# A change to a kernel

A Trainium2 kernel in raw Bass. Each change is traced through the code before it is run; then its result is given, and at the end why.

## The inputs

The reference program's inputs, by name, type and shape:

~~~text
x: float32 [4, 512, 512]
ctx_1024: float32 [4, 512, 256]
L0_xattn_in_proj_w: float32 [512, 256]
L0_xattn_conv_w: float32 [512, 4]
L0_xattn_conv_b: float32 [512]
L0_xattn_x_proj_w: float32 [48, 512]
L0_xattn_dt_proj_w: float32 [512, 16]
L0_xattn_dt_proj_b: float32 [512]
L0_xattn_A_log: float32 [512, 16]
L0_xattn_D: float32 [512]
L0_ffn_w1: float32 [2048, 512]
L0_ffn_w2: float32 [512, 2048]
L1_xattn_Wq: float32 [512, 2048]
L1_xattn_Wk: float32 [256, 2048]
L1_xattn_Wv: float32 [256, 2048]
L1_xattn_Wo: float32 [2048, 512]
L1_xattn_gq: float32 [128]
L1_xattn_gk: float32 [128]
L1_ffn_gate: float32 [8, 512]
L1_ffn_expert_bias: float32 [8]
L1_ffn_w1: float32 [8, 256, 512]
L1_ffn_w2: float32 [8, 512, 256]
L1_ffn_w3: float32 [8, 256, 512]
L1_ffn_shared_w1: float32 [256, 512]
L1_ffn_shared_w2: float32 [512, 256]
L1_ffn_shared_w3: float32 [256, 512]
~~~

## The kernel

This version passes the check below. Parts that the changes do not touch are left out, as marked.

~~~python
import concourse.bass as bass
from concourse import mybir
from contextlib import ExitStack
F32 = mybir.dt.float32
BF16 = mybir.dt.bfloat16
ALU = mybir.AluOpType
ACT = mybir.ActivationFunctionType
AX = mybir.AxisListType
RMAX = bass.bass_isa.ReduceOp.max
P = 128
B, L, DM = 4, 512, 512
NT = L // P
NC = DM // P
CD = 256
CC = CD // P
DI, DS, DC, DR = 512, 16, 4, 16
EC = DI // P
HID = 2048
HG, HK = HID // 512, HID // P
H, D = 16, 128
GH = 2
NG = H // GH
GW = GH * D
# ... lines 24 to 31 left out
TC = 8
# ... lines 33 to 39 stand in the diff
FIRST = [("A", 0), ("A", 1), ("CV", 0), ("CV", 1), ("B", 0), ("C", 0), ("TERN", 0)]
LAST = [s for s in ORDER if s[0] not in ("A", "CV", "B", "C")]
def offsets(order):
    at, out = {"px": 0, "py": 0}, {}
# ... lines 44 to 46 left out
    assert all(n % 2 == 0 for n in at.values())
    return out, {r: n // 2 for r, n in at.items()}
HALF_START = {"px": 3, "py": 0}
# ... lines 50 to 59 stand in the diff
    ctx = ExitStack()
    with ctx:
        def sb(name, shape, dt=F32):
            return ctx.enter_context(nc.sbuf_tensor(name, shape, dt))
        def sem(name):
            return ctx.enter_context(nc.semaphore(name))
# ... lines 66 to 72 stand in the diff
        ones = sb("ones", [P, P])
        tri = sb("tri", [P, E_, E_])
        minus_half = sb("minus_half", [P, 8])
        minus_magic = sb("minus_magic", [P, 1])
        eps = sb("eps", [P, 1])
# ... lines 78 to 86 left out
        kgain = sb("kgain", [P, 1])
# ... lines 88 to 95 left out
        xc = sb("xc", [P, NT, DM])
        xnT = sb("xnT", [P, NC, L])
        ctx_att = sb("ctx_att", [P, CC, L])
# ... lines 99 to 115 left out
        oT = sb("oT", [P, GH, L])
        ftmp = oT[:]
        v_sb = sb("v_sb", [P, NT, GW])
        xqT = v_sb[:].rearrange("p t w -> p (t w)").bitcast(BF16).rearrange("p (c q) -> p c q", c=NC)
        qk_raw = sb("qk_raw", [P, 2, NT, GW])
        qraw = qk_raw[:, 0]
# ... lines 122 to 125 left out
        hqm = qkT[:].rearrange("p j h q -> p (j h q)")
# ... lines 127 to 133 stand in the diff
        w_abs = qk_raw[:].rearrange("p j t w -> p (j t w)")
# ... lines 135 to 140 left out
        wk = sb("wk", [P, CC, GW])
        wq = sb("wq", [P, NC, GW])
        wv = sb("wv", [P, CC, GW])
        wo = sb("wo", [P, GH, DM])
        rden = sb("rden", [P, GH, NT])
        den = sb("den", [P, GH, NT])
# ... lines 147 to 157 stand in the diff
        ln_r = sb("ln_r", [P, 4, NT])
# ... lines 159 to 179 left out
        px = [ctx.enter_context(nc.psum_tensor(f"px{i}", [P, 512], F32)) for i in range(2)]
        pp = [ctx.enter_context(nc.psum_tensor(f"pp{i}", [P, 512], F32)) for i in range(2)]
        ps = [ctx.enter_context(nc.psum_tensor(f"ps{i}", [P, 512], F32)) for i in range(2)]
# ... lines 183 to 197 left out
        gain_step = sem("gain_step")
# ... lines 199 to 203 left out
        ctx_att_in = sem("ctx_att_in")
        px_full = [sem("px_full0"), sem("px_full1")]
        px_drained = [sem("px_drained0"), sem("px_drained1")]
# ... lines 207 to 219 left out
        hc_done = [sem("hc_done0"), sem("hc_done1")]
# ... lines 221 to 231 left out
        wk_in, wq_in, wv_in, wo_in = sem("wk_in"), sem("wq_in"), sem("wv_in"), sem("wo_in")
        pp_full = [sem("pp_full0"), sem("pp_full1")]
        pp_drained = [sem("pp_drained0"), sem("pp_drained1")]
# ... lines 235 to 245 stand in the diff
        q_scaled = sem("q_scaled")
        ds_step = [sem("ds_step0"), sem("ds_step1")]
        rden_done = sem("rden_done")
        po_full = sem("po_full")
# ... lines 250 to 269 left out
        def at(turn_, seg, j):
            halves, off = turn_
            banks, full, drained = rings[RING[seg[0]]]
            use = off[seg] + j
            return banks[use % 2][:], full[use % 2], drained[use % 2], halves[RING[seg[0]]] + use // 2 + 1
        def wait_drained(eng, turn_, seg, js):
            for j in js:
                _, _, drained, n = at(turn_, seg, j)
                eng.wait_ge(drained, n)
        def units_before(b):
# ... lines 280 to 299 stand in the diff
        def bc_of(s, g, i):
            if s is FIRST_SCAN:
# ... lines 302 to 304 left out
        def tern_at(j, i, q):
            use = OFF_FIRST[("TERN", 0)] + 5 * i + q
            return use % 2, HALF_START["px"] + 5 * j + use // 2 + 1
# ... lines 308 to 314 stand in the diff
        def for_batches(eng, turn):
            with eng.Fori(0, B - 1) as b:
# ... lines 317 to 331 left out
        def _(sp):
# ... lines 333 to 356 left out
            def bc_load(dst, in_, n):
                src = bc_dram.rearrange("(w n) l -> n w l", w=2)[n].rearrange("(o w) l -> o w l", o=1)
                sp.dma_start(dst, src.broadcast_to((P, 2, L))).then_inc(in_, 16)
            def w_load(which, g):
                name, dst, s, chunk = {"k": ("Wk", wk, wk_in, CC), "q": ("Wq", wq, wq_in, NC), "v": ("Wv", wv, wv_in, CC)}[which]
                src = dram[name].rearrange("(c p) w -> p c w", p=P)
# ... lines 363 to 391 stand in the diff
            def w_stage(r, i, which):
                if which == 1:
                    src = dram["w1"].rearrange("(r t p) d -> r p t d", t=4, p=P)[r]
                else:
                    src = dram["w2"].rearrange("(r t p) d -> r p t d", t=1, p=P)[r - HG]
                sp.dma_start(stage[i].rearrange("p (t d) -> p t d", t=4 if which == 1 else 1), src).then_inc(stage_in[i], 16)
# ... lines 398 to 403 left out
            bc_store(0, before_turns)
# ... lines 405 to 442 stand in the diff
                def group(g, nxt):
                    G = b * NG + g
                    bank, n = pp_at(G, units_after(b), "Q", 1)
                    sp.wait_ge(pp_full[bank], n)
                    if nxt is not None:
# ... lines 448 to 462 stand in the diff
                        bc_load(bc[:, i], bc_in[i], g * GH + GH + i)
                if not scan:
                    sp.wait_ge(x2_done, NT * B)
                    sp.wait_ge(x3_stored, 16 * B)
# ... lines 467 to 495 left out
        def _(pool):
# ... lines 497 to 516 left out
            def rstd(kind, call):
                pool.wait_ge(ln_step, 10 * call + 9)
                nc.gpsimd.tensor_tensor(ln_r[:, kind], ln_ve[:, kind], minus_half[:, 0:NT], ALU.pow).then_inc(ln_pow, 1)
# ... lines 520 to 532 stand in the diff
                rstd(1, 3 * b + 1)
# ... lines 534 to 540 stand in the diff
                        pool.wait_ge(full, n)
                    nc.gpsimd.dma_start(s_w1, dram["s_w1T"].rearrange("(c p) m -> p c m", p=P)).then_inc(mw_in, 16)
                def expert_load(e):
                    for dst, name in ((m_w1, "m_w1T"), (m_w3, "m_w3T"), (m_w2, "m_w2T")):
                        src = dram[name].rearrange("e (c p) m -> e p c m", p=P)
                        nc.gpsimd.dma_start(dst[:, e], src[e]).then_inc(mw_in, 16)
                def group(g):
                    G = b * NG + g
# ... lines 549 to 560 left out
        def _(act):
# ... lines 562 to 566 left out
            def scan_silu(s, turn_, part_):
                for e in range(*CV_PARTS[part_]):
                    bank, full, drained, n = at(turn_, ("CV", part_), e - CV_PARTS[part_][0])
                    act.wait_ge(full, n)
                    nc.scalar.activation(u[:, e], bank, ACT.Silu, bias=conv_b[:, e:e + 1]).then_inc(drained, 1)
# ... lines 572 to 597 left out
            def decay(s, g, i):
                S = s * NG + g
                if is_first(g):
                    act.wait_ge(sp_step, 4 * s + 3)
                act.wait_ge(scan_done[i], 4 * S + 4)
                for e in range(EC):
                    nc.scalar.activation(dA[i][:, e], delta[:, e], ACT.Exp, scale=a_neg[:, e, bass.ds(g * GH + i, 1)]).then_inc(exp_done[i], 1)
# ... lines 605 to 620 left out
            def w_out(j, i, which):
# ... lines 622 to 628 left out
                for q in range(4):
                    bank, n = tern_at(j, i, q + 1)
                    act.wait_ge(px_full[bank], n)
                    if which == 1:
                        dst, src = w1t[:, q, bass.ds(r * 512, 512)], px[bank][:]
                    else:
# ... lines 635 to 680 stand in the diff
                scan_silu(0, before_turns, part_)
# ... lines 682 to 688 left out
            for i in range(GH):
                decay(0, 0, i)
# ... lines 691 to 705 stand in the diff
                turn_ = turn_of(b, off)
                def rounded(seg, j, dst):
                    bank, full, drained, n = at(turn_, seg, j)
                    act.wait_ge(full, n)
                    nc.scalar.activation(dst, bank.rearrange("p (c q) -> p c q", c=4), ACT.Identity, bias=minus_magic[:, 0:1]).then_inc(drained, 1)
                def gelu(k):
                    wait_drained(act, turn_, ("F1", k), range(2, 4))
                    nc.scalar.activation(hbuf[:, k % 2], hbuf[:, k % 2], ACT.Gelu_apprx_tanh).then_inc(gelu_done, 1)
# ... lines 714 to 730 stand in the diff
                    scan_silu(b + 1, turn_, 1)
                gelu(0)
                gelu(1)
# ... lines 734 to 740 stand in the diff
                    scan_c(b + 1, turn_)
# ... lines 742 to 765 stand in the diff
                        for i in range(2):
                            for h in range(GH):
                                k = 2 * j + i
                                nc.scalar.activation(qraw[:, k, h * D:(h + 1) * D], pp[bank][:, i * GW + h * D:i * GW + (h + 1) * D], ACT.Square,
                                                     accum_out=ss[:, h * NT + k:h * NT + k + 1]).then_inc(sq_done, 1)
# ... lines 771 to 797 left out
                    def denominators_out(h):
                        act.wait_ge(rden_done, G * GH + h + 1)
                        bank, n = d_at(turn_, g, h)
                        act.wait_ge(px_full[bank], n)
                        nc.scalar.activation(den[:, h], px[bank][:, 0:NT], ACT.Copy).then_inc(px_drained[bank], 1)
                    def decays(i):
                        if scan:
# ... lines 805 to 813 stand in the diff
                        squares(0)
# ... lines 815 to 820 stand in the diff
                    if is_first(g):
                        act.wait_ge(rms_k_done, b + 2)
# ... lines 823 to 861 left out
        def _(dve):
# ... lines 863 to 869 stand in the diff
            V.tensor_tensor(kgain[:], gains[:, 0:1], gains[:, 1:2], ALU.mult).then_inc(gain_step, 1)
            dve.wait_ge(gain_step, 1)
            V.scalar_tensor_tensor(gains[:, 2:3], kgain[:], -1.0, kgain[:], ALU.mult, ALU.max).then_inc(gain_step, 1)
            dve.wait_ge(gain_step, 2)
            V.tensor_scalar(kgain[:], kgain[:], SCALE, None, ALU.mult).then_inc(gain_step, 1)
# ... lines 875 to 916 left out
            def scans(s, g, i):
                S = s * NG + g
                for e in range(EC):
                    if e == 0:
                        dve.wait_ge(dbu_done[i], S + 1)
                    dve.wait_ge(exp_done[i], 4 * S + e + 1)
                    V.tensor_tensor_scan(hb[i][:, e], dA[i][:, e], hb[i][:, e], 0.0, ALU.mult, ALU.add).then_inc(scan_done[i], 1)
# ... lines 924 to 1001 left out
            def turn(b, off, scan):
# ... lines 1003 to 1075 left out
                normalized(2, xc, apn)
                if scan:
                    softplus_end(b + 1)
# ... lines 1079 to 1088 stand in the diff
                        e = (G * GH + h) * NT
                        dve.wait_ge(p_exp, e + 2)
                        V.tensor_tensor(dsum[:, h], pT[:, h, 0], pT[:, h, 1], ALU.add).then_inc(ds_step[h], 1)
                        for k in range(2, NT):
                            dve.wait_ge(p_exp, e + k + 1)
                            dve.wait_ge(ds_step[h], G * (NT - 1) + k - 1)
                            V.tensor_tensor(dsum[:, h], dsum[:, h], pT[:, h, k], ALU.add).then_inc(ds_step[h], 1)
                    def recip(h):
                        bank, n = d_at(turn_, g, h)
# ... lines 1098 to 1105 stand in the diff
                            times_b(b + 1, g, 0)
                            scans(b + 1, g, 0)
# ... lines 1108 to 1111 left out
                    else:
                        if scan:
                            times_b(b + 1, g, 0)
# ... lines 1115 to 1125 stand in the diff
                    key_sums(G, 1)
# ... lines 1127 to 1202 left out
        def _(pe):
            def mm(out, lhsT, rhs, first, last, **kw):
                return nc.tensor.matmul(out, lhsT, rhs, start=first, stop=last, **kw)
# ... lines 1206 to 1260 left out
            def w_turned(j, i, which):
# ... lines 1262 to 1269 left out
                for q in range(4):
                    bank, n = tern_at(j, i, q + 1)
                    pe.wait_ge(px_drained[bank], n - 1)
                    for k in range(4):
                        at = k * DM + q * P if which == 1 else (4 * q + k) * P
                        out = px[bank][:, k * P:(k + 1) * P]
                        mm(out, w_plus[i][:, at:at + P], ident_bf[:], True, False)
                        m = mm(out, w_minus[i][:, at:at + P], minus_bf[:], False, True)
                    m.then_inc(px_full[bank], 1)
# ... lines 1279 to 1310 stand in the diff
            def turn(b, off, scan):
                turn_ = turn_of(b, off)
# ... lines 1313 to 1350 left out
                def ffn1_with_turned(k, k_turned):
                    ffn2_turned(k_turned, range(0, 2))
# ... lines 1353 to 1369 stand in the diff
                    scan_conv(b + 1, turn_, 1)
                ffn1(1)
# ... lines 1372 to 1389 stand in the diff
                        bank, full = use(turn_, ("AP", 0), k)
                        for c in range(NC):
                            m = nc.tensor.transpose(bank[:, c * P:(c + 1) * P], xn[:, k, c * P:(c + 1) * P], ident[:])
                        m.then_inc(full, 1)
                    wait_drained(pe, turn_, ("AP", 0), range(2, 4))
                def pp_use(G, kind, j):
                    bank, n = pp_at(G, units_after(b), kind, j)
                    pe.wait_ge(pp_drained[bank], n)
                    return bank
                def out_proj(g, k0, h):
                    G = b * NG + g
# ... lines 1401 to 1409 stand in the diff
                        pe.wait_ge(wq_in, 16 * G + 16)
                        bank = pp_use(G, "Q", j)
                        for i in range(2):
                            k = 2 * j + i
# ... lines 1414 to 1419 stand in the diff
                        for k in range(NT):
                            m = nc.tensor.transpose(pp[bank][:, k * P:(k + 1) * P], qraw[:, k, h * D:(h + 1) * D], ident[:])
                        m.then_inc(pp_full[bank], 1)
# ... lines 1423 to 1428 stand in the diff
                        if use >= 2:
# ... lines 1430 to 1436 stand in the diff
                            m.then_inc(po_full, 1)
                    def denominators(h):
                        pe.wait_ge(ds_step[h], (G + 1) * (NT - 1))
                        bank, n = d_at(turn_, g, h)
                        pe.wait_ge(px_drained[bank], n - 1)
                        for k in range(NT):
                            m = mm(px[bank][:, k:k + 1], dsum[:, h, k * P:(k + 1) * P], ones[:, 0:1], True, True)
                        m.then_inc(px_full[bank], 1)
                    if is_first(g):
# ... lines 1446 to 1459 stand in the diff
                    scores(0, 2)
# ... lines 1461 to 1553 left out
                xt_turned(0, 0, k)
# ... lines 1555 to 1561 stand in the diff
# ... lines 1562 to 1589 left out
~~~

## The check

Each version is built for the chip and then run in the instruction-level simulator with its race detector on. The run must end, and the outputs must be finite and agree with the reference within bounds. A version can fail by a data race, a semaphore race, a deadlock, NaN or inf, wrong values, a read of memory that it has not written, or a refusal by the build. The simulator fills memory that was never written with NaN and refuses most reads of bytes that still belong to an earlier tile. The race detector takes semaphore waits and drains, with what follows from them, as order. Queue order serves between TensorE's matmuls and transposes, except in the row-tile case below; on another engine it does not order a compute instruction's write after an earlier compute instruction's read, whatever the distance. It also counts as data races, when nothing orders them, two engines on one PSUM bank and 32-partition quadrant, reads included; two matmuls from different row tiles of one tiling mode into one bank and quadrant; and two Pool instructions in which different Q7 cores both read or both write the same 16 partitions, the cores being counted from each operand's start partition. A wait on an engine's compute instruction covers its earlier compute instructions. Most reads of SBUF or PSUM bytes last written under another tensor's name are refused, padding included.

## Change 1, to the kernel above

~~~diff
--- before.py
+++ after.py
@@ -33,7 +33,7 @@
 assert TC == NG == 2 * HG
 RING = {"F1": "px", "F2": "px", "W": "px", "POST": "px", "TERN": "px",
         "A": "py", "CV": "py", "XQ": "py", "B": "py", "F2T": "py", "C": "py", "AP": "py"}
-SEG_SIZE = {"A": 2, "XQ": 4, "F1": 4, "B": 2, "F2T": 4, "F2": 1, "C": 4, "AP": 4, "W": NG * (NT * GH + GH), "POST": 4, "TERN": 5 * TC}
+SEG_SIZE = {"A": 2, "XQ": 4, "F1": 4, "B": 2, "F2T": 4, "F2": 1, "C": 4, "AP": 4, "W": NG * (3 * 2 + GH), "POST": 4, "TERN": 5 * TC}
 CV_PARTS = [(0, 3), (3, EC)]
 ORDER = [("A", 0), ("POST", 0), ("A", 1), ("CV", 0), ("XQ", 0), ("F1", 0), ("CV", 1), ("F1", 1), ("B", 0), ("F2T", 0), ("F1", 2),
          ("F2", 0), ("C", 0), ("F2T", 1), ("F1", 3), ("F2", 1), ("F2T", 2), ("F2", 2), ("F2T", 3), ("F2", 3), ("AP", 0), ("W", 0)]
@@ -50,10 +50,12 @@
 OFF_FIRST, HALF_FIRST = offsets(FIRST)
 OFF_LOOP, HALF_LOOP = offsets(ORDER)
 OFF_LAST, HALF_LAST = offsets(LAST)
-U_FIRST, U_TURN = 12, 4
 U_ALL = B * NG
-KV_OFF = {"K": 0, "V": 2, "KT": 4}
-KV_HALF = 3
+U_TURN = 2
+G_FIRST = NG - U_TURN
+U_FIRST = G_FIRST * (B - 1)
+K_OFF = {"KT": 0, "SS": 2}
+K_HALF = 2
 PP_OFF = {"Q": 0, "QT": 2}
 PP_HALF = 2
 def program(nc, t):
@@ -66,7 +68,6 @@
         bc_dram = nc.dram_tensor("bc_dram", (2 * DS, L), F32).ap()
         x3_dram = nc.dram_tensor("x3_dram", (B, L, DM), F32).ap()
         kt_dram = nc.dram_tensor("kt_dram", (U_ALL, P, GH, L), F32).ap()
-        v_dram = nc.dram_tensor("v_dram", (U_ALL, P, NT, GW), F32).ap()
         ident = sb("ident", [P, P])
         ident_bf = sb("ident_bf", [P, P], BF16)
         minus_bf = sb("minus_bf", [P, P], BF16)
@@ -127,7 +128,7 @@
         qkT_bf = hqm.bitcast(BF16)
         dsum = sb("dsum", [P, 2, L])
         ctx_ssm = dsum
-        kraw = dsum[:].rearrange("p s q -> p (s q)").rearrange("p (t w) -> p t w", t=NT)
+        k_sq = dsum
         stage = [hbuf[:, i] for i in range(2)]
         w_plus = [qkT_bf[:, 0:HID], oT[:].rearrange("p h q -> p (h q)").bitcast(BF16)]
         w_minus = [qkT_bf[:, HID:2 * HID], xqT.rearrange("p c q -> p (c q)")]
@@ -147,11 +148,11 @@
         ss = sb("ss", [P, GH * NT])
         ssv = sb("ssv", [P, GH * NT])
         rms = sb("rms", [P, GH * NT])
-        ss_k = sb("ss_k", [P, GH * NT])
         ssv_k = sb("ssv_k", [P, U_ALL * GH * NT])
         rms_k = sb("rms_k", [P, U_ALL * GH * NT])
-        stages_first = (wo[:, :, :], wq[:, :, :])
-        stages_turn = (xnT[:, 0:GH, :], xnT[:, GH:2 * GH, :].rearrange("p c q -> p (c q)").rearrange("p (t w) -> p t w", t=NT))
+        k_stage_first = [wo[:, :, :], wq[:].rearrange("p c w -> p (c w)").rearrange("p (h q) -> p h q", h=GH)]
+        k_stage_turn = [xnT[:, 0:GH, :], xnT[:, GH:2 * GH, :]]
+        k_stage_end = qraw.rearrange("p t w -> p (t w)").rearrange("p (h q) -> p h q", h=GH)
         ln_st = sb("ln_st", [P, 4, NT, 6])
         ln_mv = sb("ln_mv", [P, 4, NT, 2])
         ln_ve = sb("ln_ve", [P, 4, NT])
@@ -235,11 +236,13 @@
         ps_full = [sem("ps_full0"), sem("ps_full1")]
         p_exp = sem("p_exp")
         sq_done = sem("sq_done")
-        kt_in, v_in = sem("kt_in"), sem("v_in")
-        k_stored, v_stored = sem("k_stored"), sem("v_stored")
-        k_rows = sem("k_rows")
+        kt_in = sem("kt_in")
+        k_stored = [sem("k_stored0"), sem("k_stored1")]
         k_squares = sem("k_squares")
-        k_means = sem("k_means")
+        v_full = [sem("v_full0"), sem("v_full1")]
+        v_out = [sem("v_out0"), sem("v_out1")]
+        o2_full = [sem("o2_full0"), sem("o2_full1")]
+        o2_added = [sem("o2_added0"), sem("o2_added1")]
         rms_k_done = sem("rms_k_done")
         ssv_done = sem("ssv_done")
         rms_done = sem("rms_done")
@@ -280,20 +283,28 @@
             return b * U_TURN + U_FIRST
         def units_after(b):
             return U_ALL if isinstance(b, int) and b == B - 1 else b * U_TURN + (U_FIRST + U_TURN)
-        def kv_at(U, groups, kind, j):
-            use = KV_OFF[kind] + j
-            return use % 2, U * KV_HALF + groups * PP_HALF + use // 2 + 1
+        def k_at(U, groups, kind, j):
+            use = K_OFF[kind] + j
+            return use % 2, U * K_HALF + groups * PP_HALF + use // 2 + 1
         def pp_at(G, units, kind, j):
             use = PP_OFF[kind] + j
-            return use % 2, units * KV_HALF + G * PP_HALF + use // 2 + 1
-        W_HALF = NT // 2 * GH + 1
+            return use % 2, units * K_HALF + G * PP_HALF + use // 2 + 1
+        W_HALF = 4
         def w_at(turn_, g, k, h):
             halves, off = turn_
-            assert off[("W", 0)] % 2 == 0
-            return k % 2, halves["px"] + off[("W", 0)] // 2 + g * W_HALF + 1 + k // 2 * GH + h + 1
+            assert off[("W", 0)] % 2 == 0 and (k < 2 or h == GH - 1)
+            return k % 2, halves["px"] + off[("W", 0)] // 2 + g * W_HALF + 1 + k // 2 + h + 1
         def d_at(turn_, g, h):
             halves, off = turn_
             return h, halves["px"] + off[("W", 0)] // 2 + g * W_HALF + 1
+        def unit_at(b, i):
+            if isinstance(b, int) and b == B - 1:
+                return units_before(b) + i, b * NG + i
+            return units_before(b) + i, b * NG + (G_FIRST + i)
+        def stored_before(b, i):
+            return b * (U_TURN // 2) + (U_FIRST // 2 + i // 2)
+        def stored_after(b):
+            return U_ALL // 2 if isinstance(b, int) and b == B - 1 else b * (U_TURN // 2) + (U_FIRST + U_TURN) // 2
         def turn_of(b, off):
             return {r: HALF_START[r] + HALF_FIRST[r] + b * HALF_LOOP[r] for r in rings}, off
         before_turns = (HALF_START, OFF_FIRST)
@@ -308,7 +319,7 @@
         block = ctx.enter_context(nc.Block())
         dram = t
         def round_units(r):
-            return [3 * (r // 2)] if r % 2 == 0 else [3 * (r // 2) + 1, 3 * (r // 2) + 2]
+            return [(n, n // G_FIRST * NG + n % G_FIRST) for n in ((0, 1, 2), (3, 4), (5, 6), (7, 8), (9, 10), (11, 12), (13, 14), (15, 16, 17))[r]]
         def each_batch(turn):
             for b in range(B):
                 turn(b, OFF_LOOP if b < B - 1 else OFF_LAST, b < B - 1)
@@ -363,29 +374,19 @@
                 sp.dma_start(dst[:], src[:, :, bass.ds(g * GW, GW)]).then_inc(s, 16)
             def ctx_load(b):
                 sp.dma_start(ctx_att[:], dram["ctxT"][b].rearrange("(c p) l -> p c l", p=P)).then_inc(ctx_att_in, 16)
-            def kv_dma(U, groups, stages, ctx_next=None):
-                bank, n = kv_at(U, groups, "K", 1)
-                sp.wait_ge(pp_full[bank], n)
-                if U + 1 < U_ALL:
-                    w_load("k", (U + 1) % NG)
-                bank, n = kv_at(U, groups, "V", 1)
-                sp.wait_ge(pp_full[bank], n)
-                if U + 1 < U_ALL:
-                    w_load("v", (U + 1) % NG)
+            def k_dma(n, G, groups, stage, g_next, ctx_next=None):
+                bank, at_ = k_at(n, groups, "KT", 1)
+                sp.wait_ge(pp_full[bank], at_)
+                if g_next is not None:
+                    w_load("k", g_next)
                 if ctx_next is not None:
                     ctx_load(ctx_next)
-                for j in range(2):
-                    bank, n = kv_at(U, groups, "V", j)
-                    sp.wait_ge(pp_drained[bank], n + 1)
-                sp.dma_start(v_dram[U], stages[1]).then_inc(v_stored, 16)
                 for h in range(GH):
-                    bank, n = kv_at(U, groups, "KT", h)
-                    sp.wait_ge(pp_drained[bank], n + 1)
-                sp.dma_start(kt_dram[U], stages[0]).then_inc(k_stored, 16)
-            def kv_load(G):
+                    bank, at_ = k_at(n, groups, "KT", h)
+                    sp.wait_ge(pp_drained[bank], at_ + 1)
+                sp.dma_start(kt_dram[G], stage).then_inc(k_stored[n % 2], 16)
+            def kt_load(G):
                 sp.dma_start(kT, kt_dram[G]).then_inc(kt_in, 16)
-            def v_load(G):
-                sp.dma_start(v_sb[:], v_dram[G]).then_inc(v_in, 16)
             def wo_load(g):
                 src = dram["Wo"].rearrange("(g h p) d -> g p h d", h=GH, p=P)
                 sp.dma_start(wo[:], src[g]).then_inc(wo_in, 16)
@@ -405,38 +406,39 @@
             for i in range(GH):
                 bc_load(bc_first[1][:, i], bc_odd_in[i], GH + i)
             ctx_load(0)
-            for w in "kv":
-                w_load(w, 0)
+            w_load("k", 0)
+            w_load("v", 0)
             for r in range(TC):
-                for U in round_units(r):
-                    kv_dma(U, 0, stages_first, 1 if U == NG - 1 or U == U_FIRST - 1 else None)
+                for n, G in round_units(r):
+                    ends = n % G_FIRST == G_FIRST - 1
+                    k_dma(n, G, 0, k_stage_first[n % 2], G_FIRST if n == U_FIRST - 1 else (n + 1) % G_FIRST,
+                          (G // NG + 1) % (B - 1) if ends else None)
                 if r + 2 < TC:
                     for i in range(GH):
                         sp.wait_ge(hc_done[i], r + 2)
                         bc_load(bc_first[r % 2][:, i], (bc_odd_in if r % 2 else bc_in)[i], (r + 2) * GH + i)
                     sp.wait_ge(stage_used[r % 2], r // 2 + 1)
                     w_stage(r + 2, r % 2, 1 if r + 2 < HG else 2)
-            sp.wait_ge(k_stored, 16 * U_FIRST)
+            for i in range(2):
+                sp.wait_ge(k_stored[i], 16 * (U_FIRST // 2))
             wo_load(0)
-            sp.wait_ge(v_stored, 16 * U_FIRST)
             w_load("q", 0)
             def x3_load(b, par):
                 sp.dma_start(x3[par][:], x3_dram[b].rearrange("(t p) d -> p t d", p=P)).then_inc(x3_in[par], 16)
             def turn(b, off, scan):
                 turn_ = turn_of(b, off)
-                units = range(units_before(b), units_after(b))
-                for U in units:
-                    kv_dma(U, b * NG, stages_turn, (b + 4) // 2 if scan and U == units[-1] else None)
-                    if scan and U == units[0]:
+                count = U_TURN if scan else NG
+                for i in range(count):
+                    n, G = unit_at(b, i)
+                    g_next = (G_FIRST + 1 if i == 0 else 0 if b == B - 2 else G_FIRST) if scan else i + 1 if i + 1 < count else None
+                    k_dma(n, G, b * NG, k_stage_end if i == count - 1 else k_stage_turn[i % 2], g_next)
+                    if scan and i == 0:
                         bc_store(b + 1, turn_)
-                sp.wait_ge(k_stored, 16 * units_after(b))
-                sp.wait_ge(v_stored, 16 * units_after(b))
+                for i in range(2):
+                    sp.wait_ge(k_stored[i], 16 * stored_after(b))
                 _, full, _, n = at(turn_, ("F2T", NT - 1), 3)
                 sp.wait_ge(full, n)
-                kv_load(b * NG)
-                _, full, _, n = at(turn_, ("F1", NT - 1), HG - 1)
-                sp.wait_ge(full, n)
-                v_load(b * NG)
+                kt_load(b * NG)
                 if scan:
                     sp.wait_ge(x2_done, NT * b + NT)
                     sp.dma_start(xs[:], dram["x"][b + 1].rearrange("(t p) d -> p t d", p=P)).then_inc(x_in, 16)
@@ -448,15 +450,18 @@
                         w_load("q", nxt)
                     elif not scan:
                         sp.dma_start(s_w3, dram["s_w3T"].rearrange("(c p) m -> p c m", p=P)).then_inc(sw_in, 16)
+                    sp.wait_ge(v_full[1], G + 1)
+                    if nxt is not None:
+                        w_load("v", nxt)
                     if not is_first(g):
                         bank, n = w_at(turn_, g - 1, NT - 1, GH - 1)
                         sp.wait_ge(px_full[bank], n)
                         wo_load(g)
                     if not (isinstance(g, int) and g == NG - 1):
                         sp.wait_ge(ps_full[1], (G + 1) * (GH * NT // 2))
-                        kv_load(G + 1)
-                        sp.wait_ge(po_full, (G + 1) * GH)
-                        v_load(G + 1)
+                        kt_load(G + 1)
+                    elif scan:
+                        ctx_load(b + 1)
                 def next_bc(g):
                     for i in range(GH):
                         sp.wait_ge(hc_done[i], (b + 1) * NG + g + 2)
@@ -520,13 +525,22 @@
             def row_rms(G):
                 pool.wait_ge(ssv_done, G + 1)
                 nc.gpsimd.tensor_tensor(rms[:], ssv[:], minus_half[:, 0:NT * GH], ALU.pow).then_inc(rms_done, 1)
-            def key_rms(first, end):
-                pool.wait_ge(k_means, end)
-                at = slice(first * GH * NT, end * GH * NT)
-                nc.gpsimd.tensor_tensor(rms_k[:, at], ssv_k[:, at], minus_half[:, 0:1].broadcast_to((P, (end - first) * GH * NT)),
-                                        ALU.pow).then_inc(rms_k_done, 1)
+            def key_rms(b, end, groups, cols):
+                for h in range(GH):
+                    bank, n = k_at(end - 1, groups, "SS", h)
+                    pool.wait_ge(pp_drained[bank], n + 1)
+                dst, src = cols(rms_k), cols(ssv_k)
+                half = minus_half[:, 0:1].rearrange("p (o n) -> p o n", o=1).broadcast_to(tuple(src.shape))
+                nc.gpsimd.tensor_tensor(dst, src, half, ALU.pow).then_inc(rms_k_done, 1)
+            def first_columns(t):
+                return t[:, 0:(B - 1) * NG * GH * NT].rearrange("p (b n) -> p b n", b=B - 1)[:, :, 0:G_FIRST * GH * NT]
+            def turn_columns(b):
+                def cols(t):
+                    first = 0 if b == B - 1 else G_FIRST
+                    return t[:].rearrange("p (b n) -> p b n", b=B)[:, b:b + 1, first * GH * NT:NG * GH * NT]
+                return cols
             rstd(0, 0)
-            key_rms(0, U_FIRST)
+            key_rms(0, U_FIRST, 0, first_columns)
             def turn(b, off, scan):
                 if scan:
                     diagonals(b + 1)
@@ -534,7 +548,7 @@
                 rstd(2, 3 * b + 2)
                 if scan:
                     log_error(b + 1)
-                key_rms(units_before(b), units_after(b))
+                key_rms(b, units_after(b), b * NG, turn_columns(b))
                 if not scan:
                     for i in range(2, 4):
                         _, full, _, n = at(turn_of(B - 1, OFF_LAST), ("POST", 0), i)
@@ -635,46 +649,24 @@
                         dst = w2t[:, 4 * q:4 * q + 4, bass.ds((r - HG) * P, P)]
                         src = px[bank][:].rearrange("p (k d) -> p k d", k=4)
                     nc.scalar.activation(dst, src, ACT.Copy).then_inc(px_drained[bank], 1)
-            def kv_out(U, groups, stages):
-                first = isinstance(U, int) and U == 0
-                for j in range(2):
-                    bank, n = kv_at(U, groups, "K", j)
-                    act.wait_ge(pp_full[bank], n)
-                    nc.scalar.activation(kraw[:, 2 * j:2 * j + 2, :].rearrange("p t w -> p (t w)"), pp[bank][:], ACT.Copy).then_inc(k_rows, 1)
-                    act.wait_ge(k_rows, U * 2 + j + 1)
-                    if j == 0 and not first:
-                        act.wait_ge(k_means, U)
-                    for i in range(2):
-                        for h in range(GH):
-                            k = 2 * j + i
-                            slot = pp[bank][:, i * GW + h * D:i * GW + (h + 1) * D]
-                            m = nc.scalar.activation(slot, slot, ACT.Square, accum_out=ss_k[:, h * NT + k:h * NT + k + 1])
-                            if i * GH + h < 3:
-                                m.then_inc(k_squares, 1)
-                            else:
-                                m.then_inc(pp_drained[bank], 1)
-                act.wait_ge(k_squares, U * 6 + 6)
-                for j in range(2):
-                    bank, n = kv_at(U, groups, "K", j)
-                    act.wait_ge(pp_drained[bank], n + 1)
-                if first:
+            def k_out(n, G, groups, stage, par, stored):
+                start = isinstance(n, int) and n == 0
+                for h in range(GH):
+                    bank, at_ = k_at(n, groups, "KT", h)
+                    act.wait_ge(pp_full[bank], at_)
+                    nc.scalar.activation(k_sq[:, h], pp[bank][:], ACT.Square).then_inc(k_squares, 1)
+                    if start:
+                        act.wait_ge(gain_step, 3)
+                    if h == 0 and not (isinstance(n, int) and n < 2):
+                        act.wait_ge(k_stored[par], stored * 16)
+                    nc.scalar.activation(stage[:, h], pp[bank][:], ACT.Copy, scale=kgain[:, 0:1]).then_inc(pp_drained[bank], 1)
+                if start:
                     act.wait_ge(const_set, 4)
-                nc.scalar.activation(ssv_k[:, bass.ds(U * (GH * NT), GH * NT)], ss_k[:], ACT.Identity, bias=eps[:, 0:1],
-                                     scale=1.0 / D).then_inc(k_means, 1)
-                for j in range(2):
-                    bank, n = kv_at(U, groups, "V", j)
-                    act.wait_ge(pp_full[bank], n)
-                    if j == 0 and not first:
-                        act.wait_ge(v_stored, U * 16)
-                    nc.scalar.activation(stages[1][:, 2 * j:2 * j + 2, :].rearrange("p t w -> p (t w)"), pp[bank][:], ACT.Copy).then_inc(pp_drained[bank], 1)
                 for h in range(GH):
-                    bank, n = kv_at(U, groups, "KT", h)
-                    act.wait_ge(pp_full[bank], n)
-                    if first:
-                        act.wait_ge(gain_step, 3)
-                    elif h == 0:
-                        act.wait_ge(k_stored, U * 16)
-                    nc.scalar.activation(stages[0][:, h], pp[bank][:], ACT.Copy, scale=kgain[:, 0:1]).then_inc(pp_drained[bank], 1)
+                    bank, at_ = k_at(n, groups, "SS", h)
+                    act.wait_ge(pp_full[bank], at_)
+                    nc.scalar.activation(ssv_k[:, bass.ds(G * (GH * NT) + h * NT, NT)], pp[bank][:, 0:NT], ACT.Identity, bias=eps[:, 0:1],
+                                         scale=1.0 / D).then_inc(pp_drained[bank], 1)
             scan_a(0, before_turns)
             act.wait_ge(const_in, 16 * 15)
             for part_ in range(2):
@@ -691,15 +683,11 @@
             d_times_u(0)
             for r in range(TC):
                 j, odd, which = r // 2, r % 2, 1 if r < HG else 2
-                units = round_units(r)
                 w_sums(j, odd, which)
-                kv_out(units[0], 0, stages_first)
-                if r + 1 < TC:
-                    decay(0, r + 1, 0)
-                for U in units[1:]:
-                    kv_out(U, 0, stages_first)
-                if r + 1 < TC:
-                    decay(0, r + 1, 1)
+                for i, (n, G) in enumerate(round_units(r)):
+                    k_out(n, G, 0, k_stage_first[n % 2], n % 2, n // 2)
+                    if i < GH and r + 1 < TC:
+                        decay(0, r + 1, i)
                 w_out(j, odd, which)
             gate_silu(0, 0)
             def turn(b, off, scan):
@@ -714,17 +702,18 @@
                 def hq_out(k):
                     for j in range(4):
                         rounded(("F2T", k), j, hqT[:, k % 2, 4 * j:4 * j + 4, :])
-                U0 = units_before(b)
-                def kv_outs(first, end):
+                count = U_TURN if scan else NG
+                def k_outs(first, end):
                     for i in range(first, end):
-                        kv_out(U0 + i, b * NG, stages_turn)
+                        k_out(*unit_at(b, i), b * NG, k_stage_end if i == count - 1 else k_stage_turn[i % 2], i % 2, stored_before(b, i))
                 if scan:
                     act.dma_start(ctx_ssm[:], dram["ctxT"][b + 1].rearrange("(c p) l -> p c l", p=P)).then_inc(ctx_ssm_in, 16)
                     scan_a(b + 1, turn_)
-                    scan_silu(b + 1, turn_, 0)
                 for i in range(GH):
                     act.wait_ge(hc_done[i], b * NG + (NG + 1))
-                kv_outs(0, 1 if scan else 2)
+                k_outs(0, 1 if scan else 2)
+                if scan:
+                    scan_silu(b + 1, turn_, 0)
                 for k in range(NT):
                     rounded(("XQ", 0), k, xqT[:, :, k * P:(k + 1) * P])
                 if scan:
@@ -734,7 +723,7 @@
                 if scan:
                     scan_b(b + 1, turn_)
                 else:
-                    kv_outs(2, 3)
+                    k_outs(2, 3)
                 hq_out(0)
                 gelu(2)
                 if scan:
@@ -742,24 +731,30 @@
                 hq_out(1)
                 gelu(3)
                 hq_out(2)
-                kv_outs(*((1, 2) if scan else (3, 5)))
+                if not scan:
+                    k_outs(3, 5)
                 if scan:
                     softplus_abs(turn_)
                 hq_out(3)
-                kv_outs(*((2, 3) if scan else (5, 7)))
+                if not scan:
+                    k_outs(5, 7)
                 if scan:
                     softplus_exp(b + 1)
                     softplus_ln(b + 1)
-                kv_outs(*((3, 4) if scan else (7, 8)))
+                k_outs(count - 1, count)
                 def xn_out():
-                    act.wait_ge(k_stored, units_after(b) * 16)
-                    act.wait_ge(v_stored, units_after(b) * 16)
+                    act.wait_ge(k_stored[0], stored_after(b) * 16)
+                    act.wait_ge(k_stored[1], stored_after(b) * 16 - 16)
                     for k in range(NT):
                         bank, full, drained, n = at(turn_, ("AP", 0), k)
                         act.wait_ge(full, n)
                         nc.scalar.activation(xnT[:, :, k * P:(k + 1) * P], bank.rearrange("p (c q) -> p c q", c=NC), ACT.Copy).then_inc(drained, 1)
                 def group(g):
                     G = b * NG + g
+                    def v_rows_out():
+                        for j in range(2):
+                            act.wait_ge(v_full[j], G + 1)
+                            nc.scalar.activation(v_sb[:, 2 * j:2 * j + 2, :].rearrange("p t w -> p (t w)"), ps[j][:], ACT.Copy).then_inc(v_out[j], 1)
                     def squares(j):
                         bank, n = pp_at(G, units_after(b), "Q", j)
                         act.wait_ge(pp_full[bank], n)
@@ -805,9 +800,11 @@
                             decay(b + 1, g, i)
                     if is_first(g):
                         xn_out()
+                        act.wait_ge(k_stored[1], stored_after(b) * 16)
                         squares(0)
                         squares(1)
                         mean_squares()
+                        v_rows_out()
                         decays(0)
                     else:
                         decays(0)
@@ -815,6 +812,7 @@
                         decays(1)
                         squares(1)
                         mean_squares()
+                        v_rows_out()
                     q_out()
                     for h in range(GH):
                         qT_out(h)
@@ -863,7 +861,7 @@
             for s, n in ((px_full[0], HALF_START["px"]), (px_full[1], HALF_START["px"]), (px_drained[0], HALF_START["px"]),
                          (px_drained[1], HALF_START["px"]), (pp_drained[0], 1), (pp_drained[1], 1), (scan_done[0], 4), (scan_done[1], 4), (y_added, 2),
                          (x3_stored, 16), (xo_done, 1), (out_stored[0], 16), (out_stored[1], 16), (silu_done, 1), (hid_done, 2), (abs_done, 1),
-                         (hc_done[0], 1), (hc_done[1], 1), (rden_done, GH)):
+                         (hc_done[0], 1), (hc_done[1], 1), (rden_done, GH), (o2_added[0], 1), (o2_added[1], 1)):
                 dve.sem_inc(s, n)
             V = nc.vector
             dve.wait_ge(const_in, 16 * 15)
@@ -1079,10 +1077,17 @@
                 def add_out(g, k0, h):
                     dve.wait_ge(rden_done, (b * NG + g) * GH + GH + h + 1)
                     for k in range(k0, k0 + 2):
-                        bank, n = w_at(turn_, g, k, h)
-                        dve.wait_ge(px_full[bank], n)
-                        V.scalar_tensor_tensor(xc[:, k], px[bank][:], rden[:, h, k:k + 1], xc[:, k],
-                                               ALU.mult, ALU.add).then_inc(px_drained[bank], 1)
+                        if k0 and h == 0:
+                            dve.wait_ge(o2_full[k % 2], b * NG + g + 1)
+                            V.scalar_tensor_tensor(xc[:, k], ps[k % 2][:], rden[:, h, k:k + 1], xc[:, k],
+                                                   ALU.mult, ALU.add).then_inc(o2_added[k % 2], 1)
+                        else:
+                            if k0:
+                                dve.wait_ge(o2_added[k % 2], b * NG + g + 2)
+                            bank, n = w_at(turn_, g, k, h)
+                            dve.wait_ge(px_full[bank], n)
+                            V.scalar_tensor_tensor(xc[:, k], px[bank][:], rden[:, h, k:k + 1], xc[:, k],
+                                                   ALU.mult, ALU.add).then_inc(px_drained[bank], 1)
                 def group(g):
                     G = b * NG + g
                     def key_sums(G, h):
@@ -1098,8 +1103,11 @@
                         dve.wait_ge(px_drained[bank], n)
                         if not is_first(g):
                             for k in range(2, NT):
-                                w_bank, n = w_at(turn_, g - 1, k, h)
-                                dve.wait_ge(px_drained[w_bank], n)
+                                if h == 0:
+                                    dve.wait_ge(o2_added[k % 2], G + 1)
+                                else:
+                                    w_bank, n = w_at(turn_, g - 1, k, h)
+                                    dve.wait_ge(px_drained[w_bank], n)
                         V.reciprocal(rden[:, h], den[:, h]).then_inc(rden_done, 1)
                     if is_first(g):
                         if scan:
@@ -1115,11 +1123,10 @@
                         add_out(g - 1, 0, 0)
                         if scan:
                             times_b(b + 1, g, 1)
+                            scans(b + 1, g, 0)
                         add_out(g - 1, 0, 1)
                         add_out(g - 1, 2, 0)
                         add_out(g - 1, 2, 1)
-                        if scan:
-                            scans(b + 1, g, 0)
                         key_sums(G, 0)
                         if scan:
                             scans(b + 1, g, 1)
@@ -1279,32 +1286,25 @@
             pe.wait_ge(ud_done, EC)
             for e in range(EC):
                 mm(y_first[e][:], ident[:], u[:, e], True, True)
-            def kv_rows(U, groups, kind, j, w):
-                bank, n = kv_at(U, groups, kind, j)
-                pe.wait_ge(pp_drained[bank], n)
-                for i in range(2):
-                    k = 2 * j + i
+            def k_unit(n, groups, loads):
+                pe.wait_ge(ctx_att_in, loads * 16)
+                pe.wait_ge(wk_in, n * 16 + 16)
+                for h in range(GH):
+                    bank, at_ = k_at(n, groups, "KT", h)
+                    pe.wait_ge(pp_drained[bank], at_)
                     for c in range(CC):
-                        m = mm(pp[bank][:, i * GW:(i + 1) * GW], ctx_att[:, c, k * P:(k + 1) * P], w[:, c], c == 0, c == CC - 1)
-                m.then_inc(pp_full[bank], 1)
-            def kv(U, groups, loads):
-                pe.wait_ge(ctx_att_in, loads * 16)
-                pe.wait_ge(wk_in, U * 16 + 16)
-                for j in range(2):
-                    kv_rows(U, groups, "K", j, wk)
-                pe.wait_ge(wv_in, U * 16 + 16)
-                for j in range(2):
-                    kv_rows(U, groups, "V", j, wv)
-                pe.wait_ge(k_rows, U * 2 + 2)
+                        m = mm(pp[bank][:], wk[:, c, h * D:(h + 1) * D], ctx_att[:, c], c == 0, c == CC - 1)
+                    m.then_inc(pp_full[bank], 1)
                 for h in range(GH):
-                    bank, n = kv_at(U, groups, "KT", h)
-                    pe.wait_ge(pp_drained[bank], n)
+                    bank, at_ = k_at(n, groups, "SS", h)
+                    pe.wait_ge(pp_drained[bank], at_)
+                    pe.wait_ge(k_squares, n * GH + h + 1)
                     for k in range(NT):
-                        m = nc.tensor.transpose(pp[bank][:, k * P:(k + 1) * P], kraw[:, k, h * D:(h + 1) * D], ident[:])
+                        m = mm(pp[bank][:, k:k + 1], k_sq[:, h, k * P:(k + 1) * P], ones[:, 0:1], True, True)
                     m.then_inc(pp_full[bank], 1)
             for r in range(TC):
-                for U in round_units(r):
-                    kv(U, 0, U // NG + 1)
+                for n, G in round_units(r):
+                    k_unit(n, 0, G // NG + 1)
                 for i in range(GH):
                     y_sum(r, i)
                 w_turned(r // 2, r % 2, 1 if r < HG else 2)
@@ -1353,17 +1353,21 @@
                     ffn1(k, range(0, 2))
                     ffn2_turned(k_turned, range(2, 4))
                     ffn1(k, range(2, 4))
-                U0 = units_before(b)
-                def kvs(first, end):
+                count = U_TURN if scan else NG
+                def ks(first, end):
                     for i in range(first, end):
-                        kv(U0 + i, b * NG, b + 3)
+                        k_unit(unit_at(b, i)[0], b * NG, b + B)
+                for i in range(2):
+                    pe.wait_ge(o2_added[i], b * NG + 1)
                 if scan:
                     scan_a(b + 1, turn_, 0)
                     scan_a(b + 1, turn_, 1)
+                    ks(0, 1)
                 scan_end(b, turn_)
                 if scan:
                     scan_conv(b + 1, turn_, 0)
-                kvs(0, 1 if scan else 2)
+                else:
+                    ks(0, 2)
                 in_quant()
                 ffn1(0)
                 if scan:
@@ -1372,18 +1376,20 @@
                 if scan:
                     scan_b(b + 1, turn_)
                 else:
-                    kvs(2, 3)
+                    ks(2, 3)
                 ffn1_with_turned(2, 0)
                 ffn2(0, 0, 4)
                 if scan:
                     scan_c(b + 1, turn_)
                 ffn1_with_turned(3, 1)
                 ffn2_with_turned(1)
-                kvs(*((1, 2) if scan else (3, 5)))
+                if not scan:
+                    ks(3, 5)
                 ffn2_with_turned(2)
-                kvs(*((2, 3) if scan else (5, 7)))
+                if not scan:
+                    ks(5, 7)
                 ffn2(3, 0, 4)
-                kvs(*((3, 4) if scan else (7, 8)))
+                ks(count - 1, count)
                 def xn_turned():
                     for k in range(NT):
                         pe.wait_ge(apn, NT * b + k + 1)
@@ -1401,9 +1407,12 @@
                     pe.wait_ge(wo_in, 16 * G + 16)
                     pe.wait_ge(o_copied, G * GH + h + 1)
                     for k in range(k0, k0 + 2):
-                        bank, n = w_at(turn_, g, k, h)
-                        pe.wait_ge(px_drained[bank], n - 1)
-                        mm(px[bank][:], oT[:, h, k * P:(k + 1) * P], wo[:, h], True, True).then_inc(px_full[bank], 1)
+                        if k0 and h == 0:
+                            mm(ps[k % 2][:], oT[:, h, k * P:(k + 1) * P], wo[:, h], True, True).then_inc(o2_full[k % 2], 1)
+                        else:
+                            bank, n = w_at(turn_, g, k, h)
+                            pe.wait_ge(px_drained[bank], n - 1)
+                            mm(px[bank][:], oT[:, h, k * P:(k + 1) * P], wo[:, h], True, True).then_inc(px_full[bank], 1)
                 def group(g):
                     G = b * NG + g
                     def q_rows(j):
@@ -1414,6 +1423,14 @@
                             for c in range(NC):
                                 m = mm(pp[bank][:, i * GW:(i + 1) * GW], xnT[:, c, k * P:(k + 1) * P], wq[:, c], c == 0, c == NC - 1)
                         m.then_inc(pp_full[bank], 1)
+                    def v_rows(j):
+                        pe.wait_ge(ctx_att_in, b * 16 + 16 * B)
+                        pe.wait_ge(wv_in, G * 16 + 16)
+                        for i in range(2):
+                            k = 2 * j + i
+                            for c in range(CC):
+                                m = mm(ps[j][:, i * GW:(i + 1) * GW], ctx_att[:, c, k * P:(k + 1) * P], wv[:, c], c == 0, c == CC - 1)
+                        m.then_inc(v_full[j], 1)
                     def q_turned(h):
                         pe.wait_ge(q_scaled, G * (NT * GH - 2) + NT + 2 * h)
                         bank = pp_use(G, "QT", h)
@@ -1423,6 +1440,8 @@
                     def scores(h, k):
                         if k == 0:
                             pe.wait_ge(kt_in, G * 16 + 16)
+                            pe.wait_ge(o2_added[0], G + 1)
+                            pe.wait_ge(o2_added[1], G + 1)
                             bank, n = pp_at(G, units_after(b), "QT", h)
                             pe.wait_ge(pp_drained[bank], n + 1)
                         use = h * NT + k
@@ -1430,7 +1449,8 @@
                             pe.wait_ge(p_exp, G * (GH * NT) + use - 1)
                         mm(ps[use % 2][:], kT[:, h, k * P:(k + 1) * P], qT[:, h], True, True).then_inc(ps_full[use % 2], 1)
                     def values(h, k):
-                        pe.wait_ge(v_in, G * 16 + 16)
+                        for j in range(2):
+                            pe.wait_ge(v_out[j], G + 1)
                         pe.wait_ge(p_exp, G * (GH * NT) + h * NT + k + 1)
                         m = mm(o_bank[h][:], v_sb[:, k, h * D:(h + 1) * D], pT[:, h, k], k == 0, k == NT - 1)
                         if k == NT - 1:
@@ -1446,14 +1466,21 @@
                         xn_turned()
                         q_rows(0)
                         q_rows(1)
+                        v_rows(0)
+                        v_rows(1)
+                        q_turned(0)
                     else:
                         q_rows(0)
                         out_proj(g - 1, 0, 0)
                         q_rows(1)
+                        v_rows(0)
+                        v_rows(1)
                         out_proj(g - 1, 0, 1)
+                        for j in range(2):
+                            pe.wait_ge(v_out[j], G + 1)
                         out_proj(g - 1, 2, 0)
+                        q_turned(0)
                         out_proj(g - 1, 2, 1)
-                    q_turned(0)
                     q_turned(1)
                     scores(0, 0)
                     scores(0, 1)
@@ -1555,7 +1582,8 @@
             pe.wait_ge(mw_in, 16 * (3 * E_ + 1))
             pe.wait_ge(sw_in, 32)
             for i in range(2):
-                pe.wait_ge(pp_drained[i], B * NG * (KV_HALF + PP_HALF) + 1)
+                pe.wait_ge(pp_drained[i], B * NG * (K_HALF + PP_HALF) + 1)
+                pe.wait_ge(o2_added[i], B * NG + 1)
                 pe.wait_ge(px_drained[i], turn_of(B - 1, OFF_LAST)[0]["px"] + HALF_LAST["px"])
             for_pairs(pe, batch)
 def kernel(**inputs):
~~~

### Trace

1. Diff, in order.
 - SEG_SIZE["W"] becomes 8*(3*2+2) = 64.
 - The constants become U_TURN 2, G_FIRST 6, U_FIRST 18, K_OFF/K_HALF.
 - v_dram, ss_k and kraw go. k_sq aliases dsum, and stages k_stage_first, k_stage_turn and k_stage_end come in.
 - Semaphores: k_stored is split in two, v_full, v_out, o2_full and o2_added come in, and v_in, v_stored, k_rows and k_means go.
 - Helpers k_at, w_at, unit_at, stored_* and round_units change.
 - SP: k_dma, kt_load, one ctx load and one wv load per group.
 - Pool: key_rms over 3-D column views.
 - ACT: k_out, v_rows_out, new orders.
 - DVE: add_out takes k=2,3 at h=0 from ps, scans(.,0) moves up, and o2_added is seeded with 1.
 - PE: k_unit, v_rows into ps, half of out_proj into ps, q_turned(0) earlier.

2. Unit numbering. The first phase has rounds of 3,2,2,2,2,2,2,3 = 18 units, with G = n//6*8 + n%6: n=0→0, n=6→8, n=17→21. Turn b<3 has n = 18+2b+i and G = 8b+6+i. Turn 3 has n = 24..31 and G = 24..31. Each of the 32 groups comes once, and U_ALL = 32.

3. Weights and context. Unit n waits `wk_in, n*16+16`. One load precedes the loop and each k_dma adds one, after pp_full of KT h=1, when wk has been read. The groups loaded are 0..5 three times, then 6 and 7 per turn, and 0 at b=2 before turn 3's 0..7. ctx loads are 0, then 1 (n=5), 2 (n=11), 0 (n=17): four loads. Turn 0 waits `b + B` = 4. ctx_load(b+1) follows `v_full[1] >= G+1` of the last group, so the context's last reader is done; turn 3 waits 7 and gets batch 3.

4. pp ring. Unit 0: KT n=1, SS n=2. KT waits pp_drained ≥ 1 (seeded), ACT drains to 2, and SS waits 2. Turn 0, group 0: units 20 give Q at 41, and drained is 1+40 = 41. Turn 1, n=20, groups 8: 40+16+1 = 57, after 1+40+16. The end wait is 32*4+1 = 129. All agree.

5. k_sq. Square raises k_squares, the Copy drains, and PE waits `k_squares, n*GH+h+1`. The next unit's Square follows ACT's own waits for SS full, so the old rows have been read. SS writes columns k:k+1 with start and stop both true. `first_mm` clears only bits, not data, as the Trainium skill's PSUM page says, so four one-shot columns in one bank survive. Operands are fp32 with 128 by 1 output columns, which is legal.

6. Is ctx_ssm, the same bytes as k_sq, still being read when k_outs(0,1) comes earlier? On PE, ks(0,1) stands after both scan_a calls, and ACT waits pp_full of KT, which covers those. The body of scan_a is left out; scan_conv(.,0) now follows the overwrite. Its segment A is the one loaded after ctx_ssm, and nothing printed has the convolution read the context.

7. Are `ones` written before SS of unit 0? Their writer is left out. ACT has waited `const_in, 16*15` before the first Square, which covers a DMA load. If Pool sets them, PE's earlier convolution presumably waits on Pool's diagonals; those lines are left out. This remains a small doubt.

8. Stages. n=2 waits k_stored[0] ≥ 16 (one store). Turn b has stored_before = 9+b+i//2 = n//2, and parity i%2 = n%2. Each parity semaphore has one DMA in flight, so no sum of two DMAs can satisfy a wait. SP waits 16*9 on both before wo and wq are loaded over the first stages. xn_out waits for all of k_stored[0] and all but the last of k_stored[1]; that last store reads qraw, and the wait before squares(0) covers it. kt_load follows both full counts.

9. key_rms. Pool waits pp_drained at SS n+1 of the last unit, an ACT increment following every ssv_k write. Columns are [P,3,48] at first, [P,1,16] per turn, [P,1,64] at the end. rms_k_done reaches b+2. ssv_k index G*8+h*4+k keeps the old column layout.

10. V through ps. v_rows(0) of group G follows values of G-1 in PE, which waited for the last p_exp, so the score banks are free. In a first group, AP drains are awaited by wait_drained, and o2_added ≥ 8b+1 is awaited at the turn's start. v_sb is overwritten by ACT after v_full, later in PE than every values and ffn1 matmul. values waits v_out on both.

11. Does scores(0,0) in a first group overwrite ps[0] while ACT copies V? o2_added alone would not stop it. But scores waits pp_drained of QT at n+1, raised by qT_out, which ACT issues after v_rows_out. That wait covers the earlier copies. In other groups PE waits v_out before the ps out_proj, and scores waits o2_added ≥ G+1 = seed 1 plus G.

12. W ring. Per group: d at +1, (0,1;h=0) +2, (0,1;h=1) +3, (2,3;h=1) +4, so W_HALF 4 and 64 uses. d of the next group waits the +4 drains. The assert admits exactly the pairs that use px; add_out and recip branch the same way.

13. DVE hazards. xc[:,k] at k=2, h=1 waits o2_added ≥ G+2, which is its own h=0 add (seed 1, then G+1 adds). The h=0 add waits o2_full, whose matmul stands after d of that group, hence after the earlier h=1 drain. recip(0) waits o2_added ≥ G+1 for k=2,3, the later DVE reads, and so covers k=0,1; recip(1) waits w_at(k,1).

14. Deadlock. PE after out_proj(0,1) waits v_out, so ACT needs decays(0), squares(0), decays(1), squares(1), mean_squares. The decays wait on scans of g-1, already in DVE's past. DVE's scans(g,0) needs decays(0), issued first by ACT. out_proj(0,1) needs add_out(0,0), before scans. q_turned(0) now precedes out_proj(2,1) and needs q_scaled; on the printed lines that follows ACT's q_out, and DVE's add_out(2,1) is not in that chain. No cycle is formed.

15. Turn start: PE ks(0,1) now precedes scan_end(b). ACT waits hc_done ≥ 8b+9 first: seed 1 plus 8(b+1) from scans finished in the preceding turn. In round 0 ACT's third k_out follows decay(0,1,1), which needs scans(0,0,1) before y_sum(0,.); nothing printed makes that scan need y_sum of its own round.

16. Weighing. No printed line shows a fault; counts match from first to last trip. The riskiest access is scores reusing ps after V in a first group, closed by `pe.wait_ge(pp_drained[bank], n + 1)`. Residual doubt lies in the unseen writer of `ones`, unseen qk_raw aliases and tails. Should one of these be open, a data race would be the likely form. The forecast is a pass.

Verdict before the run: it passes the check (chance of passing: 77 in 100).

### Result

The version passed the check. It also gave the right result on a Trainium2 chip.

## Why change 1 passed

A near version failed with a semaphore race:

~~~text
SemaphoreRace: Activation (I-2114) waits for semaphore $168 k_stored >= 496, which can be met by SP (I-566) (incremented it to 496) and also by SP (I-570) (incremented it to 512): on hardware the wait may pass after either.
~~~

From that version to this one (the hunks that bear on the fault; 5 others are left out):

~~~diff
--- before.py
+++ after.py
@@ -238,5 +238,5 @@
         sq_done = sem("sq_done")
         kt_in = sem("kt_in")
-        k_stored = sem("k_stored")
+        k_stored = [sem("k_stored0"), sem("k_stored1")]
         k_squares = sem("k_squares")
         v_full = [sem("v_full0"), sem("v_full1")]
@@ -302,4 +302,8 @@
                 return units_before(b) + i, b * NG + i
             return units_before(b) + i, b * NG + (G_FIRST + i)
+        def stored_before(b, i):
+            return b * (U_TURN // 2) + (U_FIRST // 2 + i // 2)
+        def stored_after(b):
+            return U_ALL // 2 if isinstance(b, int) and b == B - 1 else b * (U_TURN // 2) + (U_FIRST + U_TURN) // 2
         def turn_of(b, off):
             return {r: HALF_START[r] + HALF_FIRST[r] + b * HALF_LOOP[r] for r in rings}, off
@@ -381,5 +385,5 @@
                     bank, at_ = k_at(n, groups, "KT", h)
                     sp.wait_ge(pp_drained[bank], at_ + 1)
-                sp.dma_start(kt_dram[G], stage).then_inc(k_stored, 16)
+                sp.dma_start(kt_dram[G], stage).then_inc(k_stored[n % 2], 16)
             def kt_load(G):
                 sp.dma_start(kT, kt_dram[G]).then_inc(kt_in, 16)
@@ -653,5 +659,5 @@
                         act.wait_ge(gain_step, 3)
                     if h == 0 and not (isinstance(n, int) and n < 2):
-                        act.wait_ge(k_stored, n * 16 - 16)
+                        act.wait_ge(k_stored[par], stored * 16)
                     nc.scalar.activation(stage[:, h], pp[bank][:], ACT.Copy, scale=kgain[:, 0:1]).then_inc(pp_drained[bank], 1)
                 if start:
@@ -700,5 +706,5 @@
                 def k_outs(first, end):
                     for i in range(first, end):
-                        k_out(*unit_at(b, i), b * NG, k_stage_end if i == count - 1 else k_stage_turn[i % 2])
+                        k_out(*unit_at(b, i), b * NG, k_stage_end if i == count - 1 else k_stage_turn[i % 2], i % 2, stored_before(b, i))
                 if scan:
                     act.dma_start(ctx_ssm[:], dram["ctxT"][b + 1].rearrange("(c p) l -> p c l", p=P)).then_inc(ctx_ssm_in, 16)
@@ -738,5 +744,6 @@
                 k_outs(count - 1, count)
                 def xn_out():
-                    act.wait_ge(k_stored, units_after(b) * 16 - 16)
+                    act.wait_ge(k_stored[0], stored_after(b) * 16)
+                    act.wait_ge(k_stored[1], stored_after(b) * 16 - 16)
                     for k in range(NT):
                         bank, full, drained, n = at(turn_, ("AP", 0), k)
~~~

The near version broke at a wait for stage stores while a later store could still be in flight.

The near version counted all stores on one `k_stored`. In turn 3 `units_after(b)` is 32, so `act.wait_ge(k_stored, units_after(b) * 16 - 16)` asks for 496. The message says SP I-566 (to 496) and I-570 (to 512) can both meet it; by the counts these are likely the stores of units 30 and 31. Unit 31's Copy had waited only `n * 16 - 16` = 480, so both could be in flight. The deciding rule is in the message and, for the chip, in the Trainium skill's DMA page: two DMAs in flight on one semaphore can fill the count before the first has landed.

Here `.then_inc(k_stored[n % 2], 16)` splits the counts. Before unit 31's Copy, ACT waits `act.wait_ge(k_stored[par], stored * 16)` with stored = 15, that is 240, so unit 29's store has landed before unit 31's is issued. In `xn_out` the 240 wait on `k_stored[1]` is therefore already met, and 256 on `k_stored[0]` is the full count of its 16 stores, unit 30's being the last. No wait lies between two open stores of one parity.

The trace in hindsight. The forecast was right. Step 8 decided it: one store in flight per parity, with 16 for n=2, 16*9 after the first phase, and `xn_out` leaving only the last `k_stored[1]` store open; these recount correctly. Recounted and found true: 18 first units, four first context loads, 41, 57 and 129 on the pp ring, 64 W uses. One detail of step 1 is false: a quarter of out_proj goes into ps, not half, since `if k0 and h == 0` takes two of a group's eight matmuls. In step 3, "each k_dma adds one" misses the last unit of turn 3, whose `g_next` is None, and turn 3 itself loads only groups 1..7, its group 0 being the load at b=2. Neither slip touches the verdict.

Step 16 ranked the reuse of ps by `scores` above the store counts, where the near version broke. Steps 6, 7, 14 and 15 leaned partly on left-out lines: the readers of ctx_ssm, the writer of `ones`, the body of `q_out` and the first phase's calls of the scans. The pass settles those doubts for the simulator, and the right result on the chip agrees with it.

To carry over. When two DMA stores that increment one semaphore can be in flight, check every wait for less than the total; with one semaphore per stage parity, check that the earlier store of that parity is awaited before the next is issued.
